# A change to a kernel

A Trainium2 kernel in raw Bass. Each change is traced through the code before it is run; then its result is given, and at the end why.

## The inputs

The reference program's inputs, by name, type and shape:

~~~text
x: float32 [8, 128, 128]
ctx_768: float32 [8, 77, 96]
g_xattn: float32 [2]
g_ffn: float32 [2]
L0_xattn_Wq: float32 [128, 1024]
L0_xattn_Wk: float32 [96, 1024]
L0_xattn_Wv: float32 [96, 1024]
L0_xattn_Wout: float32 [1024, 128]
L0_xattn_bout: float32 [128]
L0_ffn_Wr: float32 [128, 8]
L0_ffn_W1: float32 [8, 128, 512]
L0_ffn_W3: float32 [8, 128, 512]
L0_ffn_W2: float32 [8, 512, 128]
L1_xattn_Wq: float32 [128, 1024]
L1_xattn_Wk: float32 [96, 1024]
L1_xattn_Wv: float32 [96, 1024]
L1_xattn_Wo: float32 [1024, 128]
L1_xattn_bo: float32 [128]
L1_ffn_w_router: float32 [128, 8]
L1_ffn_w_gating: float32 [128, 8]
L1_ffn_w_gate: float32 [8, 128, 512]
L1_ffn_w_up: float32 [8, 128, 512]
L1_ffn_w_down: float32 [8, 512, 128]
~~~

## The kernel

This version passes the check below. Parts that the changes do not touch are left out, as marked.

~~~python
from contextlib import ExitStack
import numpy as np
import concourse.bass as bass
from concourse import mybir
F32 = mybir.dt.float32
F32R = mybir.dt.float32r
BF16 = mybir.dt.bfloat16
U32 = mybir.dt.uint32
ALU = mybir.AluOpType
ACT = mybir.ActivationFunctionType
AX = mybir.AxisListType
P = 128
D = 128
C = 96
B, S, M = 8, 128, 77
T = B * S
TT = T // P
KEYS = B * M
KT = -(-KEYS // P)
KLAST = KEYS - (KT - 1) * P
H0, DH0 = 8, 128
H1, DH1 = 16, 64
E, F = 8, 512
FT = F // P
TOPK = 2
CAP = max(1, -(-T * TOPK * 5 // (4 * E)))
SLOTS = E * CAP
EPS = 1e-5
BANK = 512
SCALE0 = 1.5 * DH0 ** -0.5
SCALE1 = DH1 ** -0.5
def f32(ap):
    return ap.bitcast(F32)
class Split:
    def __init__(self, hi, lo):
        self.hi, self.lo = hi, lo
    def __getitem__(self, at):
        return Split(self.hi[at], self.lo[at])
    def view(self, pattern, **sizes):
        return Split(self.hi.rearrange(pattern, **sizes), self.lo.rearrange(pattern, **sizes))
def matmul3(pe, out, lhsT, rhs, start=True, stop=True):
    pe.matmul(out, lhsT.hi, rhs.hi, start=start, stop=False)
    pe.matmul(out, lhsT.hi, rhs.lo, start=False, stop=False)
    return pe.matmul(out, lhsT.lo, rhs.hi, start=False, stop=stop)
# ... lines 45 to 49 left out
    def sb(self, name, shape, dt=F32):
        return self.stack.enter_context(self.nc.sbuf_tensor("sb_" + name, shape, dt))
    def split(self, name, shape):
        return Split(self.sb(name + "_hi", shape, F32R)[:], self.sb(name + "_lo", shape, F32R)[:])
    def sem(self, name):
        self.sems.append(self.stack.enter_context(self.nc.semaphore(name)))
        return self.sems[-1]
def wait(eng, sem, value):
    if not (isinstance(value, int) and value <= 0):
        eng.wait_ge(sem, value)
class Steps:
    def __init__(self, sem):
        self.sem, self.n = sem, 0
# ... lines 63 to 79 left out
def layernorm_stats(dve, step, x, stats, moments, tiles=range(TT)):
    for t in tiles:
        last = dve.bn_stats(stats[:, t, :], x[:, t, :])
    step(last)
    for t in tiles:
        last = dve.bn_aggr(moments[:, t, :], stats[:, t, :])
    step(last)
def layernorm_variance(dve, moments, variance_eps):
    return dve.tensor_scalar(variance_eps[:], moments[:, :, 1], EPS, None, ALU.add)
def layernorm_apply(dve, x, moments, rstd, xn, done):
    for t in range(TT):
        dve.tensor_scalar(xn[:, t, :], x[:, t, :], moments[:, t, 0:1], rstd[:, t:t + 1],
                          ALU.subtract, ALU.mult).then_inc(done, 1)
def prepare0(core, g, io):
    nc = core.nc
    with ExitStack() as stack:
# ... lines 96 to 101 left out
        wqT, wkT, wvT = (c.split(n, [P, H0, w]) for n, w in (("wq0T", D), ("wk0T", C), ("wv0T", C)))
# ... lines 103 to 105 left out
        xn = c.sb("xn_first", [P, TT, D])
        stats, moments = g.stats, g.moments
        var_eps = c.sb("ln_var0", [P, TT])
        rstd = c.sb("ln_rstd0", [P, TT])
# ... lines 110 to 114 left out
        var_done, rstd_done, xn_done = c.sem("a_var"), c.sem("a_rstd"), c.sem("a_xn")
        pe_done, hi_done, lo_done = c.sem("a_pe"), c.sem("a_hi"), c.sem("a_lo")
        wout_hi, wout_lo = c.sem("a_wouthi"), c.sem("a_woutlo")
        WQ, WK, CTX, QK, WV = range(5)
        KEY = [5, 6, 7, 8, 11, 12, 13, 14]
        VO, XN = 9, 10
        V0 = 15
        JOBS = V0 + KT
        WARM = {WQ: 14, QK: 8, KEY[0]: 4}
        def slot(j):
            return g.psum[:, 2 * (j % 4):2 * (j % 4) + 2, :].rearrange("p b n -> p (b n)")
        def evacuation(j):
# ... lines 127 to 143 left out
            rows = P if kt < KT - 1 else KLAST
# ... lines 145 to 162 left out
        def _(act):
# ... lines 164 to 168 left out
            for j in range(JOBS):
# ... lines 170 to 172 left out
                ps, to, factor = evacuation(j)
# ... lines 174 to 193 left out
        def _(dve):
            step = Chain(dve, g.dve_steps)
            dve.memset(warm[:], 0.0).then_inc(warm_done, 1)
            for j in range(JOBS):
# ... lines 198 to 204 left out
                ps, to, factor = evacuation(j)
# ... lines 206 to 212 left out
        def _(pe):
            pe.wait_ge(warm_done, 1)
            for j in range(JOBS):
# ... lines 216 to 221 left out
                if j == CTX:
                    pe.wait_ge(loaded["ctx"], 32)
                    for kt in range(KT):
                        rows = P if kt < KT - 1 else KLAST
                        last = pe.transpose(ps[0:C, kt * P:kt * P + rows], ctx_rows[0:rows, kt, :],
                                            g.ident[0:rows, 0:rows])
                elif j in (WQ, WK, WV):
                    name, w, rows = {WQ: ("wq", wq, D), WK: ("wk", wk, C), WV: ("wv", wv, C)}[j]
# ... lines 230 to 253 left out
                else:
                    pe.wait_ge(lo_done, VO + 1)
                    kt = j - V0
                    rows = P if kt < KT - 1 else KLAST
# ... lines 258 to 262 left out
PAIR = 2
# ... lines 264 to 270 left out
        last = dve.bn_aggr(g.moments[:, t, :], g.stats[:, t, :])
# ... lines 272 to 276 left out
def route_power(pool, g, p):
    r = g.route
    pool.wait_ge(r.var_done, p + 1)
    pool.tensor_tensor(r.rstd[:, tiles_of(p)], r.var[:, tiles_of(p)], g.minus_half[:, tiles_of(p)],
                       ALU.pow).then_inc(r.rstd_done, 1)
# ... lines 282 to 290 left out
        last = pe.transpose(r.turned_ps[:, i * P:(i + 1) * P], r.xn[:, p * PAIR + i, :], g.ident[:])
# ... lines 292 to 301 left out
        last = pe.matmul(r.logits_ps[:, i, :], r.xnT[:, i * P:(i + 1) * P], r.wr[:], start=True, stop=True)
# ... lines 303 to 311 left out
        last = dve.max(r.top[:, t, :], r.logits[:, t, :])
# ... lines 313 to 317 left out
        last = dve.max_index(r.index[:, t, :], r.top[:, t, :], r.logits[:, t, :])
# ... lines 319 to 323 left out
def route_choose(dve, g, p):
    r = g.route
    at = tiles_of(p)
    dve.wait_ge(r.expert_done, p + 1)
    for k in range(TOPK):
        last = dve.tensor_tensor(r.chosen[:, k, at, :], r.lane[:],
                                 r.expert[:, at, k:k + 1].to_broadcast([P, PAIR, E]), ALU.is_equal)
    last.then_inc(r.chosen_done, 1)
def route_counted(eng, g, p):
    r = g.route
    at = tiles_of(p)
# ... lines 335 to 360 left out
        last = dve.tensor_tensor(r.places[:, k], r.pos_ps(p), r.chosen[:, k, tiles_of(p), :], ALU.mult)
# ... lines 362 to 366 left out
def route_over(dve, own, g, p):
    r = g.route
    at = tiles_of(p)
# ... lines 370 to 372 left out
def route_address(eng, own, g, p):
    r = g.route
    at = tiles_of(p)
# ... lines 376 to 384 left out
def route_scatter(pool, g, t, k):
    r = g.route
    pool.wait_ge(r.at_done, t // PAIR + 1)
    pool.indirect_dma_start(
        out=g.expert_in, out_offset=bass.IndirectOffsetOnAxis(ap=r.scatter_at[:, k, t:t + 1], axis=0),
        in_=r.xn[:, t, :], in_offset=None, bounds_check=SLOTS - 1,
        oob_is_err=False).then_inc(r.scattered, 16)
def alloc_routing(core, g):
# ... lines 393 to 396 left out
    r.xn, r.xnT = core.sb("xn0", [P, TT, D]), core.sb("xn0T", [D, PAIR * P])
    r.var, r.rstd = core.sb("ln_var1", [P, TT]), core.sb("ln_rstd1", [P, TT])
# ... lines 399 to 402 left out
    r.index, r.expert = core.sb("top_index", [P, TT, 8], U32), core.sb("top_expert", [P, TT, TOPK])
# ... lines 404 to 407 left out
        core.sb(n, [P, TOPK, TT]) for n in ("pos", "over", "slot_base", "where_to"))
# ... lines 409 to 417 left out
    r.back_ps, r.turned_ps = bank[:, 0:PAIR * D], bank[:, PAIR * D:PAIR * D + PAIR * P]
    r.logits_ps = bank[:, 0:PAIR * E].rearrange("p (t e) -> p t e", e=E)
    def pos_ps(p):
        at = g.psum[:, 0, :] if p == TT // PAIR - 2 else bank
        return at[:, PAIR * E:2 * PAIR * E].rearrange("p (t e) -> p t e", e=E)
    r.pos_ps = pos_ps
def attention0(core, g, io):
    nc = core.nc
    with ExitStack() as stack:
# ... lines 427 to 432 left out
        pad_done, r = c.sem("b_pad"), g.route
        scores_done, max_done, exp_done = c.sem("b_scores"), c.sem("b_max"), c.sem("b_exp")
        recip_done, norm_done = c.sem("b_recip"), c.sem("b_norm")
        turned, hi_done, lo_done = c.sem("b_turned"), c.sem("b_hi"), c.sem("b_lo")
# ... lines 437 to 456 left out
            return turn - 1 if 0 < turn < TURNS else None
        def late(turn):
            return turn - 2 if turn > 1 else None
        block = stack.enter_context(nc.Block())
# ... lines 461 to 466 stand in the diff
                    sp.dma_start(g.weights1[j][i][0:rows, :], io[name][:, i * F:(i + 1) * F]
                                 ).then_inc(g.weights1_loaded[j], 16)
        @block.gpsimd
        def _(pool):
# ... lines 471 to 483 left out
            def step(turn, s):
                if exists(turn, s - 2):
# ... lines 486 to 488 left out
                    pool.tensor_tensor(w, w, rden[:, u % 4:u % 4 + 1].to_broadcast([P, KEYS]),
                                       ALU.mult).then_inc(norm_done, 1)
                if turn == 0 and s == 3:
                    own(pool.tensor_scalar(r.gated_bias[:], g.bias0[:], g.gates[:, 0:1], None, ALU.mult))
                if turn == 0 and s in (5, 7, 9, 11):
                    at = tiles_of((s - 5) // 2)
                    own.need()
                    pool.tensor_tensor(g.x[:, at, :], g.x[:, at, :],
                                       r.gated_bias[:].unsqueeze(1).to_broadcast([P, PAIR, D]),
                                       ALU.add).then_inc(r.biased, 1)
# ... lines 499 to 529 left out
        def _(pe):
            def values_product(turn, u, a, b):
                h = (u // 2) % H0
                for kt in range(a, b):
                    rows = P if kt < KT - 1 else KLAST
# ... lines 535 to 611 left out
        def _(dve):
            own = Own(dve, g.dve_steps)
            def step(turn, s):
# ... lines 615 to 619 left out
                if exists(turn, s - 2):
                    u = s - 2
                    for i, (a, b) in enumerate(CHUNKS):
                        dve.wait_ge(hi_done, unit(turn, u) * 2 + i + 1)
                        dve.tensor_tensor(weightsT[(u // 2) % 2].lo[:, a:b, u % 2, :],
                                          turned_bank(i)[:, 0:(b - a) * P].rearrange("p (k q) -> p k q", q=P),
                                          f32(weightsT[(u // 2) % 2].hi[:, a:b, u % 2, :]),
                                          ALU.subtract).then_inc(lo_done, 1)
# ... lines 628 to 631 left out
                if s == 5 and exists(turn, s - 6):
                    at = tiles_of(turn - 1)
                    dve.wait_ge(back_done, turn)
                    dve.wait_ge(r.biased, turn)
                    dve.scalar_tensor_tensor(out=g.x[:, at, :], in0=back_ps.rearrange("p (t d) -> p t d", d=D),
                                             scalar=g.gates[:, 0:1], in1=g.x[:, at, :],
                                             op0=ALU.mult, op1=ALU.add).then_inc(r.x_done, 1)
# ... lines 639 to 677 left out
def load_expert(sp, io, names, e, raw, loaded, which=(0, 1, 2)):
# ... lines 679 to 687 left out
SLOT_TILES = [(0, 112), (112, 216), (216, CAP)]
NSLOT = len(SLOT_TILES)
CREDIT = 16
FIRST_SLOTS, LIKE_SLOTS = SLOT_TILES[0][1], SLOT_TILES[1][1] - SLOT_TILES[1][0]
def move_slots(queue, dram, e, tile, sem, to_dram):
    for src, dst in ((dram[bass.ds(e * CAP, FIRST_SLOTS), :], tile[0:FIRST_SLOTS, 0, :]),
                     (dram[bass.ds(e * CAP + FIRST_SLOTS, 2 * LIKE_SLOTS), :].rearrange("(s p) d -> p s d", s=2),
                      tile[0:LIKE_SLOTS, 1:NSLOT, :])):
        if to_dram:
# ... lines 697 to 704 stand in the diff
    cuts = [first] + [b * M for b in range(1, B) if first < b * M < end] + [end]
    return [(a // M, a % M, z - a, a - first) for a, z in zip(cuts, cuts[1:])]
def values_stored_by(n):
    return 16 * sum(len(value_segments(m)) for m in range(n % VALUE_RING, n + 1, VALUE_RING))
def value_rows(n):
    return P if n // 2 < KT - 1 else KLAST
def value_product(pe, g, n, ps):
    kt, odd = n // 2, n % 2
    for i in range(2):
        first = odd * (H1 // 2) + 4 * i
        last = matmul3(pe, ps[0:value_rows(n), i, :], g.ctxT[:, kt * P:kt * P + value_rows(n)],
                       g.vo1[:, first:first + 4, :].view("p h d -> p (h d)"))
    return last
def value_copy(act, g, n, ps):
    if n >= VALUE_RING:
        act.wait_ge(g.values_stored[n % VALUE_RING], values_stored_by(n - VALUE_RING))
    return act.copy(g.staged_values[n % VALUE_RING][0:value_rows(n)].rearrange("p h d -> p (h d)"),
                    ps[0:value_rows(n)].rearrange("p b n -> p (b n)"))
def store_values(sp, g, n):
    for b, k, rows, at in value_segments(n):
        sp.dma_start(g.values1[b].rearrange("(h o k) d -> o k h d", o=2, k=M)[n % 2, k:k + rows],
                     g.staged_values[n % VALUE_RING][at:at + rows]).then_inc(g.values_stored[n % VALUE_RING], 16)
def wait_values(sp, g, b):
    end = ((b + 1) * M - 1) // P * 2 + 2
    for n in range(max(0, end - VALUE_RING), end):
        sp.wait_ge(g.values_stored[n % VALUE_RING], values_stored_by(n))
def dispatch(core, g, io):
# ... lines 732 to 769 stand in the diff
            sp.wait_ge(r.scattered, 16 * TT * TOPK)
            for i in range(2):
# ... lines 772 to 810 stand in the diff
            def evacuate(j):
                ps, to, factor = evacuation(j)
                dve.wait_ge(hi_done, j + 1)
                if factor == 1.0:
                    dve.tensor_tensor(to.lo, ps, f32(to.hi), ALU.subtract).then_inc(lo_done, 1)
                else:
                    for o in range(2):
                        last = dve.scalar_tensor_tensor(out=to.lo[:, o], in0=ps[:, o], scalar=factor,
                                                        in1=f32(to.hi[:, o]), op0=ALU.mult, op1=ALU.subtract)
                    last.then_inc(lo_done, 1)
            for t in range(last_pair * PAIR, TT):
# ... lines 822 to 845 stand in the diff
            step(dve.tensor_copy(g.gather_at[:], where_from[:]))
            dve.wait_ge(second_done, 1)
            step(dve.tensor_scalar(total[:], second[:], 1.0, 1e-12, ALU.add, ALU.add))
            step(dve.reciprocal(g.token_weights[:, 0, :], total[:]))
            step(dve.tensor_tensor(g.token_weights[:, 1, :], second[:], g.token_weights[:, 0, :], ALU.mult))
            step(dve.tensor_scalar(r.over[:], r.over[:], -1.0 / (1 << 16), 1.0, ALU.mult, ALU.add))
            step(dve.tensor_tensor(g.token_weights[:], g.token_weights[:], r.over[:], ALU.mult))
# ... lines 853 to 898 stand in the diff
        c = core.scope(stack)
        TILES, NT, FIRST, LIKE = SLOT_TILES, NSLOT, FIRST_SLOTS, LIKE_SLOTS
        parts = [[c.split(f"ews{i}_{n}", [P, F]) for n in range(3)] for i in range(2)]
        tokensT = [c.split(f"etokT{i}", [D, CAP]) for i in range(2)]
        silu = [c.sb(f"esilu{i}", [P, CAP]) for i in range(2)]
        hidden = [c.sb(f"ehidden{i}", [P, CAP]) for i in range(2)]
        hid = [c.split(f"ehid{i}", [P, FT, CAP]) for i in range(2)]
        down_out = c.sb("edownT", [D, CAP])
        result = [c.sb(f"eresult{i}", [P, NT, D]) for i in range(2)]
        raw, w_loaded, w2_loaded = g.expert_w, g.expert_w_loaded, g.expert_w2_loaded
        rows, r_loaded = g.expert_rows, g.expert_rows_loaded
        up_w_hi, up_w_lo, down_w_hi, down_w_lo = (c.sem("d_" + n) for n in ("uwhi", "uwlo", "dwhi", "dwlo"))
        stored = g.experts_stored
        turned, turned_hi, turned_lo = c.sem("d_turned"), c.sem("d_turnedhi"), c.sem("d_turnedlo")
        up_done, silu_done, mult_done = c.sem("d_up"), c.sem("d_silu"), c.sem("d_mult")
        hid_hi, hid_lo = c.sem("d_hidhi"), c.sem("d_hidlo")
        down_done, result_done = c.sem("d_down"), c.sem("d_result")
        down_copied, back_done = c.sem("d_downout"), c.sem("d_back")
        def turns(step, engine):
            for i in range(2):
                step(0, i)
            with engine.Fori(1, E // 2 - 1) as turn:
                for i in range(2):
                    step(turn, i)
            step(E // 2 - 1, 0)
            step(E // 2 - 1, 1, ahead=False)
# ... lines 925 to 928 left out
        turned_ps = g.psum[:, 4, 0:CAP]
        back_ps = g.psum[:, 7, 0:NT * D].rearrange("p (s d) -> p s d", d=D)
        def before(turn, i):
            return isinstance(turn, int) and turn * 2 + i < 0
# ... lines 933 to 951 stand in the diff
                i = i % 2
                return pool.tensor_tensor(parts[i][n].lo, raw[i][n][:], f32(parts[i][n].hi), ALU.subtract)
            def up_low(turn, i, n):
                e = turn * 2 + i
# ... lines 956 to 958 left out
            def step(turn, i, ahead=True):
                e = turn * 2 + i
                if ahead:
                    for n in range(2):
                        up_low(turn, i + 1, n)
                wait(pool, down_done, e - 1)
                pool.wait_ge(down_w_hi, e + 1)
                low(i, 2).then_inc(down_w_lo, 1)
# ... lines 967 to 970 left out
        def _(act):
            def split_weight(turn, i, n):
# ... lines 973 to 979 left out
                act.copy(parts[i % 2][n].hi, raw[i % 2][n][:]).then_inc(down_w_hi if n == 2 else up_w_hi, 1)
            def tokens_hi(turn, i):
                act.wait_ge(turned, turn * 2 + i + 1)
                act.copy(tokensT[i % 2].hi, turned_ps).then_inc(turned_hi, 1)
            def hidden_high(turn, i, f):
# ... lines 985 to 990 left out
                act.copy(hid[i % 2].hi[:, f, :], hidden[f % 2][:]).then_inc(hid_hi, 1)
# ... lines 992 to 1025 left out
        def _(dve):
# ... lines 1027 to 1049 left out
            def step(turn, i, ahead=True):
                e = turn * 2 + i
                for f in range(FT):
                    n = e * FT + f
                    if f == 0:
                        copy_down(turn, i - 2)
                        hidden_low(turn, i - 1, FT - 1)
                    if f == 2:
                        copy_result(turn, i - 2)
                    dve.wait_ge(silu_done, n + 1)
                    wait(dve, hid_lo, n - 1)
                    dve.tensor_tensor(hidden[f % 2][:], silu[f % 2][:], up_bank(f, 1), ALU.mult).then_inc(mult_done, 1)
                    if f == 2 and ahead:
                        tokens_lo(turn, i + 1)
                    if f > 0:
                        hidden_low(turn, i, f - 1)
# ... lines 1066 to 1070 left out
            dve.tensor_tensor(parts[0][1].lo, raw[0][1][:], f32(parts[0][1].hi), ALU.subtract).then_inc(up_w_lo, 1)
# ... lines 1072 to 1078 left out
        def _(pe):
            def transposes(turn, i):
# ... lines 1081 to 1086 left out
                last.then_inc(turned, 1)
# ... lines 1088 to 1108 left out
            def step(turn, i, ahead=True):
                e = turn * 2 + i
                pe.wait_ge(up_w_lo, e * 2 + 2)
                pe.wait_ge(turned_lo, e + 1)
                for f in range(FT):
                    n = e * FT + f
                    wait(pe, mult_done, n - 1)
                    for which in range(2):
                        last = matmul3(pe, up_bank(f, which), parts[i][which][:, f * P:(f + 1) * P], tokensT[i])
                    last.then_inc(up_done, 1)
                    down(turn, i - 1, f)
                    if f == 0 and ahead:
                        transposes(turn, i + 1)
                    if f == 1:
                        back(turn, i - 2)
            pe.sem_inc(result_done, 1)
            transposes(0, 0)
            turns(step, pe)
            for f in range(FT):
                down(E // 2, -1, f)
            for i in range(2):
                back(E // 2, i - 2)
def combine(core, g, io):
    nc = core.nc
# ... lines 1133 to 1155 stand in the diff
            return slice(d * T // 2, (d + 1) * T // 2)
# ... lines 1157 to 1162 stand in the diff
                pool.wait_ge(g.experts_stored[i], CREDIT + 32 * (E // 2))
            for t in range(TT):
                for k in range(TOPK):
                    pool.indirect_dma_start(
# ... lines 1167 to 1174 stand in the diff
                pool.tensor_tensor(g.x[:, t, :], g.x[:, t, :], gated_bias[:], ALU.add)
# ... lines 1176 to 1195 stand in the diff
                act.copy(g.xn1T.hi[:, half(d)], turned_ps(d)).then_inc(x_hi, 1)
        @block.vector
# ... lines 1198 to 1211 stand in the diff
                                                  scalar=g.token_weights[:, k, t:t + 1], in1=g.x[:, t, :],
# ... lines 1213 to 1249 stand in the diff
def load_values(sp, g, b, i):
    rows = g.values1.rearrange("b n d -> (b n) d")[bass.ds(b * N1, N1), :]
    sp.dma_start(g.raw_values[i][:, 0:NT1 - 1, :],
                 rows[0:(NT1 - 1) * P, :].rearrange("(t p) d -> p t d", p=P)).then_inc(g.values_loaded[i], 16)
    sp.dma_start(g.raw_values[i][0:LAST1, NT1 - 1, :], rows[(NT1 - 1) * P:N1, :]).then_inc(g.values_loaded[i], 16)
def attention1(core, g, io):
    nc = core.nc
    with ExitStack() as stack:
        c = core.scope(stack)
        NT, LAST = NT1, LAST1
# ... lines 1260 to 1270 left out
        v_hi, v_lo = c.sem("e_vhi"), c.sem("e_vlo")
        scores_done, max_done, sub_done, exp_done = (c.sem("e_" + n) for n in ("scores", "max", "sub", "exp"))
        den_done, rden_done, norm_done = c.sem("e_den"), c.sem("e_rden"), c.sem("e_norm")
        turned, hi_done, lo_done = c.sem("e_turned"), c.sem("e_hi"), c.sem("e_lo")
# ... lines 1275 to 1292 left out
        def turns(step, engine):
            for turn in range(B // 2 + 1):
                for i in range(2):
                    step(turn, i, turn < B // 2, turn > 0)
# ... lines 1297 to 1303 left out
            def step(turn, i, new, old):
                if new and old:
                    b = turn * 2 + i
                    wait_values(sp, g, b)
                    sp.wait_ge(v_lo, b - 1)
                    load_values(sp, g, b, i)
# ... lines 1310 to 1313 left out
        def _(pool):
            for i in range(2):
                pool.memset(weights[i][:, N1:NT * P], 0.0).then_inc(pad_done, 1)
            def step(turn, i, new, old):
                if not middle(turn, i, new):
                    return
                b = turn * 2 + i - 1
                j = buffer_before(i)
                pool.wait_ge(rden_done, b + 1)
                pool.tensor_tensor(by_head[j], by_head[j], rden[:].unsqueeze(2).to_broadcast([P, H1, M]),
                                   ALU.mult).then_inc(norm_done, 1)
                pool.wait_ge(v_hi, b + 1)
                pool.tensor_tensor(value_low(j), raw_values[j][:], f32(value_high(j)), ALU.subtract).then_inc(v_lo, 1)
# ... lines 1327 to 1352 left out
        def _(dve):
            def normalise(b, i):
                dve.wait_ge(exp_done, b * 2 + 2)
                dve.tensor_reduce(paired(den), shifted(i % 2), AX.X, ALU.add).then_inc(den_done, 1)
                dve.wait_ge(den_done, b + 1)
                wait(dve, norm_done, b)
                dve.reciprocal(rden[:], den[:]).then_inc(rden_done, 1)
            def step(turn, i, new, old):
# ... lines 1361 to 1381 left out
                if old:
                    dve.wait_ge(pv_done, b)
                    rows = g.x[:, b - 2, :]
# ... lines 1385 to 1391 left out
        def _(pe):
            def step(turn, i, new, old):
# ... lines 1394 to 1410 left out
                if old:
                    pe.wait_ge(v_lo, b - 1)
                    wait(pe, x_done, b - 1)
                    for p, (a, z) in enumerate(CHUNKS):
                        pe.wait_ge(lo_done, (b - 2) * NC + p + 1)
                        for t in range(a, z):
                            rows = P if t < NT - 1 else LAST
# ... lines 1418 to 1426 left out
def experts1(core, g, io, out):
    nc = core.nc
    with ExitStack() as stack:
        c = core.scope(stack)
        HALF = T // 2
        HT = TT // 2
# ... lines 1433 to 1473 left out
        xn, stats, moments = c.sb("xn2", [P, TT, D]), g.stats, g.moments
        var_eps, rstd = c.sb("ln_var3", [P, TT]), c.sb("ln_rstd3", [P, TT])
        r_loaded, var_done, rstd_done, r_hi, r_lo = (c.sem("f_" + n) for n in ("rld", "var", "rstd", "rhi", "rlo"))
        xn_done, turned, x_hi, x_lo = (c.sem("f_" + n) for n in ("xn", "turned", "xhi", "xlo"))
        def turned_ps(d):
            return g.psum[:, d, :]
        def turns(step, engine):
            for i in range(2):
                step(0, i)
            with engine.Fori(1, E // 2 - 1) as turn:
                for i in range(2):
                    step(turn, i)
            for i in range(2):
                step(E // 2 - 1, i)
            step(E // 2, 0, drain=True)
        def first(turn, i):
            return isinstance(turn, int) and turn == 0 and i == 0
        def ahead(turn, i):
# ... lines 1492 to 1498 left out
            def step(turn, i, drain=False):
                if drain:
                    return
                e = turn * 2 + i
                if isinstance(turn, int) and turn == 0:
                    if i == 0:
                        sp.wait_ge(mixT_done, 1)
                        sp.dma_start(g.mix.rearrange("e (t p) -> (e t) p", p=P), mixT[:]).then_inc(mix_stored, 16)
                        sp.wait_ge(mix_stored, 16)
                    load_spread(e, i)
                    return
                sp.wait_ge(up_w_lo, e - 1)
                sp.wait_ge(down_w_lo, e - 1)
                load_expert(sp, io, LAYER1_EXPERTS, e, raw[i], w_loaded[i])
                sp.wait_ge(mixed_done, (e - 1) * 2)
                load_spread(e, i)
# ... lines 1515 to 1600 left out
        def _(dve):
# ... lines 1602 to 1669 left out
            for n in range(4):
                dve.wait_ge(back_done, n + 1)
                wait(dve, x_done, n - 1)
                rows = g.x[:, n % 2 * HT:(n % 2 + 1) * HT, :]
# ... lines 1674 to 1676 left out
        def _(pe):
            def step(turn, i, drain=False):
# ... lines 1679 to 1681 left out
                for u in range(UNITS):
# ... lines 1683 to 1696 left out
                    if first(turn, i) and u == 4:
                        pe.wait_ge(mix_done, 1)
                        pe.transpose(mixT_ps, mix[:].rearrange("p e t -> p (e t)"), g.ident[:]).then_inc(mix_turned, 1)
# ... lines 1700 to 1710 left out
            for t in range(TT):
                pe.wait_ge(xn_done, t + 1)
                last = pe.transpose(turned_ps(t // HT)[:, t % HT * P:(t % HT + 1) * P], xn[:, t, :], g.ident[:])
                if t % HT == HT - 1:
                    last.then_inc(turned, 1)
# ... lines 1716 to 1721 left out
            for d in range(2):
                pe.wait_ge(sum_done, (E - 2) * 2 + d + 1)
                for t in range(HT):
                    at = d * HALF + t * P
# ... lines 1726 to 1732 left out
def alloc(core, nc):
# ... lines 1734 to 1736 left out
    g.psum = core.stack.enter_context(nc.psum_tensor("ps_all", [P, 8, BANK], F32))
    g.x = core.sb("x", [P, TT, D])
    g.stats, g.moments = core.sb("ln_stats", [P, TT, 6]), core.sb("ln_moments", [P, TT, 2])
    g.ident = core.sb("ident", [P, P])
    g.zeros = core.sb("zeros", [P, 4 * D])
    g.minus_half = core.sb("minus_half", [P, TT])
# ... lines 1743 to 1746 left out
    flat = [w for pair in g.expert_w for w in pair]
    g.weights1 = [flat[0:2], flat[2:4], flat[4:6]]
    g.weights1_loaded = [core.sem(f"ld_weights1_{j}") for j in range(3)]
# ... lines 1750 to 1754 left out
    g.gather_at = core.sb("gather_at", [P, TOPK, TT], U32)
    g.token_weights = core.sb("token_weights", [P, TOPK, TT])
    g.ctxT = core.split("ctxT", [C, KEYS])
    g.expert_in = nc.dram_tensor("expert_in", [SLOTS, D], F32, kind="Internal").ap()
    g.expert_out = nc.dram_tensor("expert_out", [SLOTS, D], F32, kind="Internal").ap()
    g.values1 = nc.dram_tensor("values1", [B, H1 * M, D], F32, kind="Internal").ap()
    g.mix = nc.dram_tensor("mix", [E, T], F32, kind="Internal").ap()
# ... lines 1762 to 1769 stand in the diff
    io = dict(io)
    io["x"] = io["x"].rearrange("b s d -> (b s) d")
    io["ctx"] = io["ctx_768"].rearrange("b m c -> (b m) c")
    with ExitStack() as stack:
        core = Core(nc, stack)
# ... lines 1775 to 1782 left out
        with ExitStack() as layer1:
            c1 = core.scope(layer1)
            g.folds = c1.sb("folds", [P, 4 * H1 * D], F32R)
            part = [g.folds[0:C, i * H1 * D:(i + 1) * H1 * D] for i in range(4)]
            g.qk1 = Split(part[0], part[1]).view("p (a o i d) -> p a o i d", a=2, o=2, d=D)
            g.vo1 = Split(part[2], part[3]).view("p (h d) -> p h d", d=D)
            g.staged_values = [c1.sb(f"vstage{i}", [P, H1 // 2, D]) for i in range(VALUE_RING)]
            dispatch(core, g, io)
            experts0(core, g, io)
            g.xn1T = c1.split("xn1T", [D, T])
            g.raw_values = [c1.sb(f"vraw{i}", [P, NT1, D]) for i in range(2)]
            g.keys1 = c1.split("keys1", [D, B, H1, M])
            combine(core, g, io)
            attention1(core, g, io)
        experts1(core, g, io, out.rearrange("b s d -> (b s) d"))
_INS = ["x", "ctx_768", "g_xattn", "g_ffn",
        "L0_xattn_Wq", "L0_xattn_Wk", "L0_xattn_Wv", "L0_xattn_Wout", "L0_xattn_bout",
        "L0_ffn_Wr", "L0_ffn_W1", "L0_ffn_W3", "L0_ffn_W2",
        "L1_xattn_Wq", "L1_xattn_Wk", "L1_xattn_Wv", "L1_xattn_Wo", "L1_xattn_bo",
# ... lines 1802 to 1806 left out
    arrays, io = {}, {}
# ... lines 1808 to 1810 left out
        io[name] = nc.dram_tensor(f"in_{name}_dram", a.shape, mybir.dt.from_np(a.dtype), kind="ExternalInput").ap()
# ... lines 1812 to 1815 left out
~~~

## The check

Each version is built for the chip and then run in the instruction-level simulator with its race detector on. The run must end, and the outputs must be finite and agree with the reference within bounds. A version can fail by a data race, a semaphore race, a deadlock, NaN or inf, wrong values, a read of memory that it has not written, or a refusal by the build. The simulator fills memory that was never written with NaN and refuses most reads of bytes that still belong to an earlier tile.

## Change 1, to the kernel above

~~~diff
--- before.py
+++ after.py
@@ -461,6 +461,7 @@
         @block.sync
         def _(sp):
             sp.dma_start(r.wr[:], io["L0_ffn_Wr"]).then_inc(r.wr_loaded, 16)
+            sp.dma_start(g.wo1[:], io["L1_xattn_Wo"].rearrange("(t p) d -> p t d", p=P)).then_inc(g.wo1_loaded, 16)
             for j, name in enumerate(("L1_xattn_Wq", "L1_xattn_Wk", "L1_xattn_Wv")):
                 rows = io[name].shape[0]
                 for i in range(2):
@@ -697,8 +698,8 @@
             src, dst = dst, src
         queue.dma_start(dst, src).then_inc(sem, 16)
 VALUE_JOBS = 2 * KT
-EARLY_VALUES = 4
-VALUE_RING = 4
+EARLY_VALUES = 6
+VALUE_RING = 6
 def value_segments(n):
     first = n // 2 * P
     end = min(first + P, KEYS)
@@ -732,38 +733,43 @@
     nc = core.nc
     with ExitStack() as stack:
         c = core.scope(stack)
-        wo = c.sb("wo1", [P, H1 // 2, D])
+        wo = g.wo1
         wqT, wkT = c.split("wq1T", [P, H1 // 2, D]), c.split("wk1T", [P, H1 // 2, C])
         wvT, wo_s = c.split("wv1T", [P, H1 // 2, C]), c.split("wo1s", [P, H1 // 2, D])
         where_from = c.sb("where_from", [P, TOPK, TT])
         lead, second, total = c.sb("lead", [P, TT]), c.sb("second", [P, TT]), c.sb("total", [P, TT])
         r, last_pair = g.route, TT // PAIR - 1
-        wo_loaded, wo_hi, wo_lo = c.sem("c_ld_wo"), c.sem("c_wohi"), c.sem("c_wolo")
+        wo_hi, wo_lo = c.sem("c_wohi"), c.sem("c_wolo")
         lead_done, second_done = c.sem("c_lead"), c.sem("c_second")
         pe_done, hi_done, lo_done = c.sem("c_pe"), c.sem("c_hi"), c.sem("c_lo")
-        WQ, WK, WV, QK, QK_B, VO, VO_B = range(7)
-        VALUES = 7
-        JOBS = VALUES + EARLY_VALUES
+        WV, WQ, WK, VO, VO_B, QK = range(6)
+        VALUES = 6
+        QK_B = VALUES + EARLY_VALUES
+        JOBS = QK_B + 1
+        RAW = {WQ: (0, D), WK: (1, C), WV: (2, C)}
         RING = 3
         def slot(j):
             return g.psum[:, 2 * (j % RING):2 * (j % RING) + 2, :]
+        def is_value(j):
+            return VALUES <= j < QK_B
+        def lows(j):
+            return j + 1 if j < QK_B else VALUES + 1
         def evacuation(j):
             ps = slot(j)
             flat = ps.rearrange("p b n -> p (b n)").rearrange("p (h n) -> p h n", n=P)
             if j == WQ:
                 return flat, wqT, 1.0
             if j in (WK, WV):
-                return flat[:, :, 0:C], (wkT, wvT)[j - WK], 1.0
+                return flat[:, :, 0:C], (wkT if j == WK else wvT), 1.0
             if j in (QK, QK_B):
-                return ps[0:C].rearrange("p o (i d) -> p o i d", d=D), g.qk1[:, j - QK], SCALE1
+                return ps[0:C].rearrange("p o (i d) -> p o i d", d=D), g.qk1[:, int(j == QK_B)], SCALE1
             i = j - VO
             return ps[0:C].rearrange("p o (h d) -> p o h d", d=D), \
                 g.vo1.view("p (o h) d -> p o h d", o=2)[:, :, 4 * i:4 * i + 4, :], 1.0
         block = stack.enter_context(nc.Block())
         @block.sync
         def _(sp):
-            sp.dma_start(wo[:], io["L1_xattn_Wo"].rearrange("(t p) d -> p t d", p=P)).then_inc(wo_loaded, 16)
-            sp.wait_ge(pe_done, WV + 1)
+            sp.wait_ge(pe_done, WK + 1)
             for i in range(2):
                 load_expert(sp, io, LAYER0_EXPERTS, i, g.expert_w[i], g.expert_w_loaded[i], (0, 1))
                 load_expert(sp, io, LAYER0_EXPERTS, i, g.expert_w[i], g.expert_w2_loaded[i], (2,))
@@ -772,39 +778,32 @@
                 move_slots(sp, g.expert_in, i, g.expert_rows[i], g.expert_rows_loaded[i], False)
         @block.gpsimd
         def _(pool):
+            route_power(pool, g, last_pair)
             t = (last_pair - 1) * PAIR
             for k in range(TOPK):
                 route_scatter(pool, g, t - 1, k)
-            route_power(pool, g, last_pair)
-            for i in range(PAIR * TOPK):
-                route_scatter(pool, g, t + i // TOPK, i % TOPK)
-            pool.wait_ge(wo_loaded, 16)
-            pool.wait_ge(wo_hi, 1)
-            pool.tensor_tensor(wo_s.lo, wo[:], f32(wo_s.hi), ALU.subtract).then_inc(wo_lo, 1)
-            t = last_pair * PAIR
-            for i in range(PAIR * TOPK):
+            for i in range(2 * PAIR * TOPK):
                 route_scatter(pool, g, t + i // TOPK, i % TOPK)
             pool.wait_ge(r.scattered, 16 * TT * TOPK)
         @block.scalar
         def _(act):
             def evacuate(j):
                 act.wait_ge(pe_done, j + 1)
-                if j >= VALUES:
+                if is_value(j):
                     value_copy(act, g, j - VALUES, slot(j)).then_inc(hi_done, 1)
                     return
                 ps, to, factor = evacuation(j)
                 act.activation(to.hi, ps, ACT.Copy, scale=factor).then_inc(hi_done, 1)
-            for j in (WQ, WK, WV):
-                evacuate(j)
+            act.wait_ge(g.wo1_loaded, 16)
+            act.copy(wo_s.hi, wo[:]).then_inc(wo_hi, 1)
+            evacuate(WV)
+            evacuate(WQ)
             route_copy(act, g, last_pair)
-            act.wait_ge(wo_loaded, 16)
-            act.copy(wo_s.hi, wo[:]).then_inc(wo_hi, 1)
-            for j in (QK, QK_B, VO, VO_B):
+            for j in range(WK, QK_B):
                 evacuate(j)
             act.wait_ge(lead_done, 1)
             act.activation(second[:], lead[:], ACT.Exp).then_inc(second_done, 1)
-            for j in range(VALUES, JOBS):
-                evacuate(j)
+            evacuate(QK_B)
         @block.vector
         def _(dve):
             step, own = Chain(dve, g.dve_steps), Own(dve, g.dve_steps)
@@ -822,24 +821,25 @@
                 route_stats(dve, own, g, t)
             route_moments(dve, own, g, last_pair)
             route_variance(dve, own, g, last_pair)
-            evacuate(WQ)
+            dve.wait_ge(wo_hi, 1)
+            dve.tensor_tensor(wo_s.lo, wo[:], f32(wo_s.hi), ALU.subtract).then_inc(wo_lo, 1)
             for t in range(last_pair * PAIR, TT):
                 route_normalise(dve, g, t)
-            evacuate(WK)
             evacuate(WV)
+            evacuate(WQ)
             route_clip(dve, g, last_pair)
             route_top(dve, own, g, last_pair)
             route_index(dve, own, g, last_pair)
             route_expert(dve, g, last_pair)
             route_choose(dve, g, last_pair)
             route_counted(dve, g, last_pair)
-            evacuate(QK)
+            evacuate(WK)
             route_places(dve, g, last_pair)
             route_sum(dve, own, g, last_pair)
             route_over(dve, own, g, last_pair)
             route_address(dve, own, g, last_pair)
             dve.tensor_tensor(lead[:], r.top[:, :, 1], r.top[:, :, 0], ALU.subtract).then_inc(lead_done, 1)
-            for j in (QK_B, VO, VO_B):
+            for j in (VO, VO_B, QK, QK_B):
                 evacuate(j)
             step(dve.tensor_scalar(where_from[:], r.pos[:], float(CAP - 1), None, ALU.min))
             step(dve.tensor_tensor(where_from[:], where_from[:], r.base[:], ALU.add))
@@ -853,46 +853,45 @@
             step(dve.tensor_scalar(g.token_weights[:], g.token_weights[:], g.gates[:, 2:3], None, ALU.mult))
         @block.tensor
         def _(pe):
-            def job(j):
-                ps = slot(j)
-                if j >= VALUES + RING:
+            def free(j):
+                if is_value(j - RING):
                     pe.wait_ge(hi_done, j - RING + 1)
-                else:
-                    wait(pe, lo_done, j - RING + 1)
-                if j in (WQ, WK, WV):
-                    pe.wait_ge(g.weights1_loaded[j], 32)
-                    rows = (D, C, C)[j]
-                    flat = ps.rearrange("p b n -> p (b n)")
-                    for i in range(H1 // 2):
-                        w = g.weights1[j][i * P // F]
-                        at = i * P % F
-                        last = pe.transpose(flat[:, i * P:i * P + rows], w[0:rows, at:at + P],
-                                            g.ident[0:rows, 0:rows])
-                elif j < VALUES:
-                    if j >= VO:
-                        pe.wait_ge(lo_done, WV + 1)
-                        pe.wait_ge(wo_lo, 1)
-                    else:
-                        pe.wait_ge(lo_done, WK + 1)
-                    lhs, rhs = (wkT, wqT) if j < VO else (wvT, wo_s)
-                    part = j in (QK_B, VO_B)
-                    for i in range(H1 // 4):
-                        for odd in range(2):
-                            at, pair = slice(odd * DH1, (odd + 1) * DH1), part * (H1 // 4) + i
-                            last = matmul3(pe, ps[0:C, odd, i * D:(i + 1) * D], lhs[at, pair, :], rhs[at, pair, :])
-                else:
-                    pe.wait_ge(lo_done, VO_B + 1)
-                    last = value_product(pe, g, j - VALUES, ps)
+                elif j >= RING:
+                    pe.wait_ge(lo_done, lows(j - RING))
+            def turn_weights(j):
+                free(j)
+                n, rows = RAW[j]
+                pe.wait_ge(g.weights1_loaded[n], 32)
+                flat = slot(j).rearrange("p b n -> p (b n)")
+                for i in range(H1 // 2):
+                    at = i * P % F
+                    last = pe.transpose(flat[:, i * P:i * P + rows], g.weights1[n][i * P // F][0:rows, at:at + P],
+                                        g.ident[0:rows, 0:rows])
                 last.then_inc(pe_done, 1)
-            job(WQ)
-            job(WK)
-            job(WV)
+            def fold(j, lhs, rhs, part):
+                free(j)
+                for i in range(H1 // 4):
+                    for odd in range(2):
+                        at, pair = slice(odd * DH1, (odd + 1) * DH1), part * (H1 // 4) + i
+                        last = matmul3(pe, slot(j)[0:C, odd, i * D:(i + 1) * D], lhs[at, pair, :], rhs[at, pair, :])
+                last.then_inc(pe_done, 1)
+            turn_weights(WV)
+            turn_weights(WQ)
             route_turn(pe, g, last_pair)
+            turn_weights(WK)
             route_logits(pe, g, last_pair)
-            job(QK)
+            pe.wait_ge(lo_done, lows(WV))
+            pe.wait_ge(wo_lo, 1)
+            fold(VO, wvT, wo_s, 0)
             route_count(pe, g, last_pair)
-            for j in range(QK_B, JOBS):
-                job(j)
+            fold(VO_B, wvT, wo_s, 1)
+            pe.wait_ge(lo_done, lows(WK))
+            fold(QK, wkT, wqT, 0)
+            pe.wait_ge(lo_done, lows(VO_B))
+            for j in range(VALUES, QK_B):
+                free(j)
+                value_product(pe, g, j - VALUES, slot(j)).then_inc(pe_done, 1)
+            fold(QK_B, wkT, wqT, 1)
 def experts0(core, g, io):
     nc = core.nc
     with ExitStack() as stack:
@@ -933,19 +932,17 @@
         block = stack.enter_context(nc.Block())
         @block.sync
         def _(sp):
-            def step(turn, i, ahead=True):
-                e = turn * 2 + i
-                if isinstance(turn, int) and turn == 0:
-                    return
+            def load(e):
+                i = e % 2
                 sp.wait_ge(up_w_lo, e * 2 - 2)
                 load_expert(sp, io, LAYER0_EXPERTS, e, raw[i], w_loaded[i], (0, 1))
                 sp.wait_ge(turned, e - 1)
                 move_slots(sp, g.expert_in, e, rows[i], r_loaded[i], False)
                 sp.wait_ge(down_w_lo, e - 1)
                 load_expert(sp, io, LAYER0_EXPERTS, e, raw[i], w2_loaded[i], (2,))
-            for n in range(EARLY_VALUES):
-                store_values(sp, g, n)
-            turns(step, sp)
+            for e in range(2, E):
+                load(e)
+                store_values(sp, g, e - 2)
         @block.gpsimd
         def _(pool):
             def low(i, n):
@@ -1133,23 +1130,25 @@
     with ExitStack() as stack:
         c = core.scope(stack)
         gathered = c.sb("gathered", [P, TT, TOPK, D])
-        xn = c.sb("xn1", [P, TT, D])
+        xn = g.route.xn
         stats, moments = g.stats, g.moments
         var_eps, rstd = c.sb("ln_var2", [P, TT]), c.sb("ln_rstd2", [P, TT])
         gated_bias = c.sb("gated_bias", [P, D])
+        HT = TT // 2
         got = [c.sem(f"v_gathered{t}") for t in range(TT)]
         pe_done, hi_done, lo_done = c.sem("v_pe"), c.sem("v_hi"), c.sem("v_lo")
         var_done, rstd_done, bias_done, pad_done = (c.sem("v_" + n) for n in ("var", "rstd", "bias", "pad"))
         xn_done, turned, x_hi = c.sem("v_xn"), c.sem("v_turned"), c.sem("v_xhi")
-        VALUES = VALUE_JOBS - EARLY_VALUES
-        JOBS = VALUES + H1
+        KEY = [*range(8), *range(12, 20)]
+        VALUE = [*range(8, 12)]
+        JOBS = len(KEY) + len(VALUE)
         RING = 3
         half_keys = KEYS // 2
         def slot(j):
             return g.psum[:, 2 * (j % RING):2 * (j % RING) + 2, :]
-        def keys(j):
-            return slot(j)[:, :, 0:half_keys].rearrange("p n (b k) -> p n b k", k=M), \
-                g.keys1[:, :, j - VALUES, :].view("p (n b) k -> p n b k", n=2)
+        def keys(h):
+            return slot(KEY[h])[:, :, 0:half_keys].rearrange("p n (b k) -> p n b k", k=M), \
+                g.keys1[:, :, h, :].view("p (n b) k -> p n b k", n=2)
         def turned_ps(d):
             return g.psum[:, 6 + d, :]
         def half(d):
@@ -1157,6 +1156,10 @@
         block = stack.enter_context(nc.Block())
         @block.gpsimd
         def _(pool):
+            def power(d):
+                at = slice(d * HT, (d + 1) * HT)
+                pool.wait_ge(var_done, d + 1)
+                pool.tensor_tensor(rstd[:, at], var_eps[:, at], g.minus_half[:, at], ALU.pow).then_inc(rstd_done, 1)
             for i in range(2):
                 pool.memset(g.raw_values[i][:, NT1 - 1, :], 0.0).then_inc(pad_done, 1)
             for i in range(2):
@@ -1167,8 +1170,9 @@
                         out=gathered[:, t, k, :], out_offset=None, in_=g.expert_out,
                         in_offset=bass.IndirectOffsetOnAxis(ap=g.gather_at[:, k, t:t + 1], axis=0)
                     ).then_inc(got[t], 16)
-            pool.wait_ge(var_done, 1)
-            pool.tensor_tensor(rstd[:], var_eps[:], g.minus_half[:], ALU.pow).then_inc(rstd_done, 1)
+                if t == TT - 3:
+                    power(0)
+            power(1)
             pool.wait_ge(bias_done, 1)
             for t in range(TT):
                 pool.wait_ge(xn_done, t + 1)
@@ -1176,20 +1180,20 @@
         @block.sync
         def _(sp):
             sp.wait_ge(pad_done, 2)
+            for n, j in enumerate(VALUE):
+                sp.wait_ge(hi_done, j + 1)
+                store_values(sp, g, EARLY_VALUES + n)
             for b in range(2):
                 wait_values(sp, g, b)
                 load_values(sp, g, b, b)
-            for n in range(EARLY_VALUES, VALUE_JOBS):
-                sp.wait_ge(hi_done, n - EARLY_VALUES + 1)
-                store_values(sp, g, n)
         @block.scalar
         def _(act):
             for j in range(JOBS):
                 act.wait_ge(pe_done, j + 1)
-                if j < VALUES:
-                    value_copy(act, g, EARLY_VALUES + j, slot(j)).then_inc(hi_done, 1)
+                if j in VALUE:
+                    value_copy(act, g, EARLY_VALUES + VALUE.index(j), slot(j)).then_inc(hi_done, 1)
                 else:
-                    ps, to = keys(j)
+                    ps, to = keys(KEY.index(j))
                     act.copy(to.hi, ps).then_inc(hi_done, 1)
             for d in range(2):
                 act.wait_ge(turned, d + 1)
@@ -1198,14 +1202,22 @@
         def _(dve):
             step = Chain(dve, g.dve_steps)
             def keys_low(first, last):
-                for j in range(VALUES + first, VALUES + last):
-                    ps, to = keys(j)
-                    dve.wait_ge(hi_done, j + 1)
+                for h in range(first, last):
+                    ps, to = keys(h)
+                    dve.wait_ge(hi_done, KEY[h] + 1)
                     dve.tensor_tensor(to.lo, ps, f32(to.hi), ALU.subtract).then_inc(lo_done, 1)
+            def variance(d):
+                at = slice(d * HT, (d + 1) * HT)
+                dve.tensor_scalar(var_eps[:, at], moments[:, at, 1], EPS, None, ALU.add).then_inc(var_done, 1)
+            def normalise(d):
+                dve.wait_ge(rstd_done, d + 1)
+                for t in range(d * HT, (d + 1) * HT):
+                    dve.tensor_scalar(xn[:, t, :], g.x[:, t, :], moments[:, t, 0:1], rstd[:, t:t + 1],
+                                      ALU.subtract, ALU.mult).then_inc(xn_done, 1)
             dve.tensor_scalar(gated_bias[:], g.bias1[:], g.gates[:, 1:2], None, ALU.mult).then_inc(bias_done, 1)
-            AFTER = (0, 0, 0, 2, 4, 7, 10, 13)
+            KEYS_BY = (3, 5, 7, 8, 8, 9, 11, 13)
             for t in range(TT):
-                keys_low(AFTER[max(t - 1, 0)], AFTER[t])
+                keys_low(KEYS_BY[t - 1] if t else 0, KEYS_BY[t])
                 dve.wait_ge(got[t], 16 * TOPK)
                 for k in range(TOPK):
                     step(dve.scalar_tensor_tensor(out=g.x[:, t, :], in0=gathered[:, t, k, :],
@@ -1213,37 +1225,39 @@
                                                   op0=ALU.mult, op1=ALU.add))
                 step(dve.bn_stats(stats[:, t, :], g.x[:, t, :]))
                 last = dve.bn_aggr(moments[:, t, :], stats[:, t, :])
-            step(last)
-            layernorm_variance(dve, moments, var_eps).then_inc(var_done, 1)
-            keys_low(AFTER[-1], H1)
-            dve.wait_ge(rstd_done, 1)
-            layernorm_apply(dve, g.x, moments, rstd, xn, xn_done)
+                if t % HT == HT - 1:
+                    step(last)
+                    variance(t // HT)
+                if t == TT - 2:
+                    normalise(0)
+            keys_low(KEYS_BY[-1], H1)
+            normalise(1)
             for d in range(2):
                 dve.wait_ge(x_hi, d + 1)
                 dve.tensor_tensor(g.xn1T.lo[:, half(d)], turned_ps(d), f32(g.xn1T.hi[:, half(d)]), ALU.subtract)
         @block.tensor
         def _(pe):
+            def turn(d):
+                for t in range(d * HT, (d + 1) * HT):
+                    pe.wait_ge(xn_done, t + 1)
+                    last = pe.transpose(turned_ps(d)[:, t % HT * P:(t % HT + 1) * P], xn[:, t, :], g.ident[:])
+                last.then_inc(turned, 1)
             for j in range(JOBS):
                 ps = slot(j)
-                if j >= RING:
-                    if j - RING < VALUES:
-                        pe.wait_ge(hi_done, j - RING + 1)
-                    else:
-                        pe.wait_ge(lo_done, j - RING - VALUES + 1)
-                if j < VALUES:
-                    last = value_product(pe, g, EARLY_VALUES + j, ps)
+                if j - RING in KEY:
+                    pe.wait_ge(lo_done, KEY.index(j - RING) + 1)
+                elif j >= RING:
+                    pe.wait_ge(hi_done, j - RING + 1)
+                if j in VALUE:
+                    last = value_product(pe, g, EARLY_VALUES + VALUE.index(j), ps)
                 else:
-                    h = j - VALUES
+                    h = KEY.index(j)
                     for b in range(2):
                         last = matmul3(pe, ps[:, b, 0:half_keys], g.qk1[:, h // 8, h % 2, h % 8 // 2, :],
                                        g.ctxT[:, b * half_keys:(b + 1) * half_keys])
                 last.then_inc(pe_done, 1)
-            for t in range(TT):
-                pe.wait_ge(xn_done, t + 1)
-                d, at = t // (TT // 2), t % (TT // 2) * P
-                last = pe.transpose(turned_ps(d)[:, at:at + P], xn[:, t, :], g.ident[:])
-                if t % (TT // 2) == TT // 2 - 1:
-                    last.then_inc(turned, 1)
+            for d in range(2):
+                turn(d)
 N1 = H1 * M
 NT1 = -(-N1 // P)
 LAST1 = N1 - (NT1 - 1) * P
@@ -1762,8 +1776,9 @@
     g.experts_stored = [core.sem(f"experts_stored{i}") for i in range(2)]
     g.dve_steps = Steps(core.sem("dve_steps"))
     alloc_routing(core, g)
+    g.wo1, g.wo1_loaded = core.sb("wo1", [P, H1 // 2, D]), core.sem("ld_wo1")
     g.values_loaded = [core.sem(f"values_loaded{i}") for i in range(2)]
-    g.values_stored = [core.sem(f"values_stored{i}") for i in range(4)]
+    g.values_stored = [core.sem(f"values_stored{i}") for i in range(VALUE_RING)]
     g.expert_in_zeroed = core.sem("expert_in_zeroed")
     return g
 def flamingo(nc, io, out):
~~~

### Trace

1. Hunks in order.
- attention0 sync: a DMA fills `g.wo1` and increments `g.wo1_loaded` by 16.
- Constants: `EARLY_VALUES` and `VALUE_RING` become 6.
- dispatch setup: jobs become WV 0, WQ 1, WK 2, VO 3, VO_B 4, QK 5, values 6..11, QK_B 12. Evacuation views follow, and sync waits on `WK + 1`.
- dispatch Pool: power first, then scatters; the low half of Wo leaves.
- dispatch Scalar, Vector and Tensor: new orders; Vector makes `wo_s.lo`; `free`, `lows`, `fold` and `turn_weights` are new.
- experts0 sync: a static loop of loads, each followed by one value store.
- combine: `xn` is `g.route.xn`; values are jobs 8..11; LayerNorm runs in two halves; sync stores before it loads.
- alloc: `wo1`, its semaphore, six `values_stored`.

2. Wo: who writes it, and is it there before the first read? The only writer is the attention0 DMA. Scalar waits `g.wo1_loaded, 16` before `act.copy(wo_s.hi, wo[:])`. Vector waits `wo_hi, 1`, which follows that wait, and Tensor waits `wo_lo, 1` before `fold(VO...)`. Shape [128, 8, 128] matches the rearranged source. Three waits cover three engines.

3. Dispatch slots, `j % 3`, banks 0..5. Counts: `pe_done` is issued WV, WQ, WK, VO, VO_B, QK, 6..11, 12, so it equals j+1. Scalar runs 0, 1, then `range(WK, QK_B)` = 2..11, then 12, so `hi_done` equals j+1. Vector runs WV, WQ, WK, VO, VO_B, QK, QK_B, so `lo_done` is 1..6, then 7.
 `free(3)` waits lo 1, `free(4)` lo 2, `free(5)` lo 3, `free(6)` lo 4, `free(8)` lo 6. `free(9)` sees job 6, a value, and waits hi 7; `free(12)` sees job 9 and waits hi 10. Each is the previous occupant of the same two banks. Vector's low read waits for `hi_done, j + 1`, so Scalar and Vector do not share a bank, and lo implies hi.

4. Operands of the folds. VO needs wvT (lo 1) and wo_s (`wo_lo`). QK needs wkT and wqT: `lows(WK)` = 3 covers both. Values need both vo1 halves: `lows(VO_B)` = 5. `evacuation`: VO gives i 0 and VO_B gives 1; `int(j == QK_B)` selects qk1 0 or 1. RAW gives WQ rows 128, and WK and WV 96 from weights1[1] and [2], matching the old indices. All three raw weights are consumed at `pe_done` 3, exactly what sync waits for before overwriting `expert_w`.

5. Can dispatch deadlock? Vector: variance, then `wo_hi` (Scalar's first action), then normalise on `rstd` (Pool's first action). Tensor's WV and WQ need nothing from Vector; `route_turn` needs xn. Scalar does WV, WQ, route_copy. Tensor's WK is free; logits follow the copy. Vector then clips and counts. Tensor's VO needs lo 1 and wo_lo, both earlier on Vector, so `route_count` is reached. Vector's `evacuate(WK)` needs hi 3, which Scalar gives right after route_copy. `route_places` then gets its count. VO_B, QK and the values need only lows up to 6, which Vector gives with no wait on `second`, and hi 7 to 9, which Scalar gives before its wait for `lead_done`. Scalar waits `lead_done`, already issued before Vector's VO, and QK_B ends it. No cycle among the printed lines; the left-out bodies of the route helpers are unchanged.

6. Routing bank: `pos_ps(2)` lies in bank 0. Does WV in slot 0 race with pair 2? No pair-2 read is printed in dispatch: Vector's body goes from `evacuate` straight to the last pair. The first job used slot 0 before as well, with the same lack of wait, so the reorder does not bring it closer.

7. Pool scatters: tile 3 twice, then `range(8)` from t = 4 gives tiles 4..7 twice. That is the same ten as before (2+4+4), so `16 * TT * TOPK` still balances. Each waits `at_done`.

8. experts0 sync. Old calls did work for e = 2..7 with identical waits; the new loop runs the same e as integers, which `load_expert` and `move_slots` already took in dispatch. Stores are n = 0..5, all evacuated in dispatch. They stand behind waits of load(2) at least, and their data were written in the block before; the old stores relied on the same boundary, with no printed wait. That boundary is the block's end, unmoved here.

9. Ring of 6 in combine. Copy n = 6 waits `values_stored[0]` for `values_stored_by(0)` = 32 (segments 77 and 51). Copies 7, 8, 9 use slots 1, 2, 3. Slots 4 and 5 hold n = 4, 5 once only. The semaphore list has length 6.
 Does sync's `wait_values(0)` on semaphore 0 for 32 mix with store 6's increments? Store 6 was issued after `hi_done, 9`, which Scalar raised after its own wait for 32, so all of store 0's increments precede the wait. For b = 1, n = 0..3 gives the same answer for 1, 2, 3. For b = 7, end = 10 and n = 4..9 cover all semaphores; b = 4 has 2..7, and `by(6)` includes n = 0.

10. combine jobs: 8 keys, 4 values, 8 keys. Tensor at j = 3 waits lo 1; j = 10 waits lo 8; j = 11 waits hi 9; j = 14 waits hi 12; j = 15 waits lo 9; j = 19 waits lo 13. Vector's `KEYS_BY` reaches 8 at t = 3, before it needs key 8 (job 12) at t = 5. At t = 0, keys 0..2 need only jobs 0..2. At the end `keys_low(13, 16)` takes hi up to 20. Tensor's j = 19 wants low 13, given at t = 7.

11. LayerNorm halves. After t = 3: `step(last)` then variance(0). Earlier aggregates are followed by stepped work, so they are covered. Pool issues gathers to t = 5, then waits `var_done` 1, which needs only got[0..3], already issued. Vector at t = 6 needs got[6], issued after power(0); then normalise(0) waits rstd 1. power(1) waits 2, given at t = 7. No cycle. Pool's bias add on tile t follows `xn_done, t + 1`, so normalise's read of x is finished.

12. `g.route.xn` as destination: the last readers are the scatter DMAs, and dispatch's Pool and sync both wait for the full scattered count. Transposes go to banks 6 and 7, outside slots 0..5; Scalar reads bank 6 after `turned` 1 while Tensor fills 7, and Vector follows `x_hi`.

13. Space: growth is 4 KiB for wo1 and 8 KiB for staging, less 4 KiB for xn1 in combine. Printed buffers there: keys1 78848, folds 32768, staging 24576, xn1T 8192, raw values 10240, gathered 8192, globals about 36 KiB; roughly 199000 of about 212800 bytes, before small unseen ones. attention1 drops gathered but has unseen allocations; its total cannot be formed, and it grows by 12 KiB. This stays open.

14. Weighing: no fault was found in the printed lines. The riskiest new access is the Scalar write of staged value 6 over value 0 with stores now spread through experts0; `act.wait_ge(g.values_stored[n % VALUE_RING], values_stored_by(n - VALUE_RING))` closes it. The remaining doubt is SBUF space in attention1. The forecast is that it passes.

Verdict before the run: it passes the check (chance of passing: 84 in 100).

### Result

The version failed with a data race.

~~~text
RaceCondition: Single-core race (core 0)
WRITE(sb_keys1_lo) without proper synchronization with prior op READ(sb_eresult0) that updates experts_stored0 to 144, but this WRITE only waited on experts_stored0 >= 112. The prior op is SDMA packets on HWDGE queue of Activation (qActDynamicHW) engines 0,1,2,3,4,5,6,7,8,9,10,11,12 (#16 on engine 0).
Prior Instruction I-4400 : ACT DMACopy out=[dt.float32@expert_out_set+260096:[[128, 104], [13312, 2], [1, 128]]] in=[dt.float32@sb_eresult0_set+128:[[384, 104], [128, 2], [1, 128]]] queue=qActDynamicHW mode=Copy oob_is_err=True cce_op=AluOpType.bypass single_packet=False ant_dge_precooked=True  update:S[experts_stored0]+=16
Current Instruction I-5216 : DVE TensorTensor wait:S[v_hi]>=1 out=[dt.float32r@sb_keys1_lo_set:[[9856, 128], [1232, 8], [1, 77]]] in=[dt.float32@ps_all_set:[[4096, 128], [512, 2], [1, 308]], dt.float32@sb_keys1_hi_set:[[9856, 128], [1232, 8], [1, 77]]] op=AluOpType.subtract  update:S[v_lo]++1
~~~

## Trying a fix

The prior instruction is Activation's second store for expert 6: 260096 / 128 = row 2032 = 6 * 320 + 112, from `eresult0`. It raises `experts_stored0` to 144 = 16 + 32 * 4; Vector had waited only to 112. The current one is Vector's low half of key 0 (`v_hi` >= 1). `keys1_lo` likely reuses the closed experts0 scope's bytes, and the block's end does not complete this DMA. `AFTER` put every low half behind `got[0]`, hence behind Pool's wait for 144. `KEYS_BY` runs `keys_low(0, 3)` before any `got`. Vector needs both full counts first, since the layout likely brings `eresult1` under key 0 too. Scalar's high halves of keys 0 to 2 had no such wait before either; later ones follow `lo_done`, so one place covers them.

~~~diff
--- before.py
+++ after.py
@@ -1217,4 +1217,6 @@
             dve.tensor_scalar(gated_bias[:], g.bias1[:], g.gates[:, 1:2], None, ALU.mult).then_inc(bias_done, 1)
             KEYS_BY = (3, 5, 7, 8, 8, 9, 11, 13)
+            for i in range(2):
+                dve.wait_ge(g.experts_stored[i], CREDIT + 32 * (E // 2))
             for t in range(TT):
                 keys_low(KEYS_BY[t - 1] if t else 0, KEYS_BY[t])
~~~

Both result buffers are then fully read before Vector writes any `keys1.lo`, and Tensor's job 3 waits for the first low half, so high halves from key 3 on follow as well. The stores were issued in experts0 and Pool already waits for the same counts, so no cycle arises and no space is added. What remains is a second fault hidden behind this one, in the value ring or in attention1's left-out lines; none is visible in the printed ones. Chance of passing: 88 in 100.

The patched version passed the check.

The pass confirms that Vector's full counts remove the reported race; the patched version was not run on a chip. It cures the fault, and all of change 1 stays. Given up is the overlap of the first low halves, and of Tensor's jobs from 3 on, with the last result stores. That `eresult1` also lies under key 0 rests on the printed allocations, and no run tested its wait alone. Scalar's high halves of keys 0 to 2 still have no such wait; that they need none rests on the same printed allocations and on the pass. A wait at the end of experts0's block would be another place.

## Why change 1 failed

The deciding rule is in the Trainium skill's page "DMA: Bandwidth & Descriptors": only the full semaphore count shows that a DMA has finished. Before the change, the first low write stood at t = 3, behind `got[0]` to `got[2]`, whose gathers Pool issued after its own wait for both full counts. A chip has no other order here either, so expert 6's stored rows could hold key data.

The trace in hindsight. Step 10 went wrong. It saw that "At t = 0, keys 0..2 need only jobs 0..2" and checked only PSUM slots and the hi and lo counts. It never asked who last used the SBUF bytes under `g.keys1`.

Comparing `AFTER` with `KEYS_BY` would have shown the lost order. The printed `result = [c.sb(...)]` in experts0's scope, the later `c1.split("keys1", ...)` and Pool's wait supply the rest. The exact overlap follows from the printed allocations too, and the lost order is visible.

Step 8 leaned on the block's end for the staged data. That holds, because Scalar's copies and no DMA write those data. The same boundary does not complete the result stores that may still read the bytes under `keys1`. Step 12 asked about DMAs still in flight for `g.route.xn` but not for `keys1`. Step 13 sized `keys1` without asking what its bytes held before. Step 14 then named the write of staged value 6 as the riskiest new access, and that one was guarded; it was wrong to leave space in attention1 as the only remaining doubt. The patched version left the counts in steps 3, 9 and 10 as they were, and they hold on recount. The doubt of step 14 about space in attention1 did not come true.

To carry over. When a change moves the first write to a buffer allocated over a closed scope earlier, find any DMA that may still read or write the old scope's bytes, and check that the writing engine has waited, directly or through others, for that DMA's full semaphore count.
